# A change to a kernel

A Trainium2 kernel in raw Bass. Each change is traced through the code before it is run; then its result is given, and at the end why.

## The inputs

From the reference program:

~~~python
kernel_name = 'mk_adaln_d1_jaxref_r4_9c84b6'
~~~

The reference program's inputs, by name, type and shape:

~~~text
L0_attn_X: float32 [4, 512, 512]
L0_attn_W_in: float32 [1536, 512]
L0_attn_b_in: float32 [1536]
L0_attn_W_out: float32 [512, 512]
L0_attn_b_out: float32 [512]
L0_ffn_gate_w: float32 [64, 512]
L0_ffn_gu_w: float32 [64, 256, 512]
L0_ffn_dp_w: float32 [64, 512, 128]
L0_ffn_sh_gate_w: float32 [128, 512]
L0_ffn_sh_up_w: float32 [128, 512]
L0_ffn_sh_down_w: float32 [512, 128]
L0_ffn_sh_gate1_w: float32 [1, 512]
L0_c: float32 [4, 512]
L0_wmod: float32 [512, 3072]
~~~

## The kernel

This version passes the check below. Parts that the changes do not touch are left out, as marked.

~~~python
from contextlib import ExitStack
import numpy as np
import concourse.bass as bass
from concourse import mybir
ALU = mybir.AluOpType
ACT = mybir.ActivationFunctionType
F32 = mybir.dt.float32
BF16 = mybir.dt.bfloat16
I32 = mybir.dt.int32
U32 = mybir.dt.uint32
P = 128
BATCH = 4
SEQ = 512
D = 512
KC = D // P
TPB = SEQ // P
TOKENS = BATCH * SEQ
TILES = TOKENS // P
ROT = D // 2
HALF = ROT // 2
EXPERTS = 64
TOPK = 8
INNER = 128
EV = EXPERTS + 1
GU = 2 * INNER
WROW = KC * GU + D
WSLOTS = 4
SLOT_COLS = TOKENS // P
PAD_ID = TOKENS
ROWS = TOKENS + P
EXPERT_TILES = TOKENS * TOPK // P + EXPERTS
FLAT = TILES + EXPERT_TILES
ROUND = 4
SHARED_ROUNDS = TILES // ROUND
ROUNDS = FLAT // ROUND
DUMMY_COL = EV * SLOT_COLS
NMOD = 6
MODC = NMOD * KC
LN_EPS = 1e-5
NEG = -3.0e38
C_ID, C_TRI, C_TRI65, C_IOTA, C_FLAT = 0, 128, 256, 256 + EV, 256 + EV + EXPERTS
C_TOK = C_FLAT + FLAT
CONSTS = C_TOK + TILES
class Tally:
    def __init__(self, sem, start=0):
        self.sem, self.start, self.n = sem, start, 0
    def mark(self, ins):
        ins.then_inc(self.sem, 1)
        self.n += 1
        return self.start + self.n
def build(nc, x_in, w_in, b_col, b_row, w_out, bout_col, gates, experts, c_t, w_mod, tables, rope_rows,
          rope_cols, out):
    slots = nc.dram_tensor("slot_table", [P * EXPERTS * SLOT_COLS, 2], I32)
    h2_rows = nc.dram_tensor("h2_rows", [ROWS, D], F32)
    acc = [nc.dram_tensor(f"ffn_sum{i}", [ROWS, D], F32) for i in range(2)]
    mod_rows = nc.dram_tensor("mod_rows", [MODC * BATCH, P], F32)
    ctx = ExitStack()
    with ctx:
        def sb(name, shape, dt=F32):
            return ctx.enter_context(nc.sbuf_tensor(name, shape, dt))
        def sem(name):
            return ctx.enter_context(nc.semaphore(name))
# ... lines 63 to 65 left out
        region = [front[:, i * 2048:(i + 1) * 2048] for i in range(6)]
# ... lines 67 to 74 left out
        wqkv = sb("wqkv", [P, KC * 3 * D])
# ... lines 76 to 82 left out
        xn = sb("xn", [P, TPB, D])
        h2 = sb("h2", [P, TPB, D])
        h2T = sb("h2T", [P, KC, SEQ])
# ... lines 86 to 140 left out
        place = sb("place", [P, TPB, TOPK], I32)
        pay = sb("pay", [P, TPB, TOPK, 2], I32)
        zero8 = sb("zero8", [P, TOPK])
        zrow = sb("zrow", [P, D])
        count_f = sb("count_f", [EV, 1])
        count_i = sb("count_i", [EV, 1], I32)
        tiles_i = sb("tiles_i", [EV, 1], I32)
        tiles_f = sb("tiles_f", [EV, 1])
        col_step = sb("col_step", [EV, 1])
        cum = sb("cum", [EV, 1])
        past = sb("past", [EV, FLAT])
        plan_f = sb("plan_f", [1, 3, FLAT])
        plan_w = sb("plan_w", [1, 2, FLAT], I32)
        plan = sb("plan", [1, 3, FLAT], I32)
        cum_i = sb("cum_i", [1, EV], I32)
        xg = [xn[:, i, :] for i in range(4)]
        ids = [sb(f"ids{i}", [P, 2], I32) for i in range(4)]
        xT = [h2T[:, 2 + i, :].rearrange("p (k t) -> p k t", k=KC) for i in range(2)]
        act = [sb(f"act{i}", [P, INNER]) for i in range(2)]
        inter = [sb(f"inter{i}", [P, INNER]) for i in range(2)]
        iT = [sb(f"iT{i}", [P, P]) for i in range(2)]
        yb = [h2T[:, i, :] for i in range(2)]
        fa = [region[0].rearrange("p (i d) -> p i d", i=TPB), region[1].rearrange("p (i d) -> p i d", i=TPB)]
        fb = [region[2].rearrange("p (i d) -> p i d", i=TPB), region[3].rearrange("p (i d) -> p i d", i=TPB)]
        bank = [ctx.enter_context(nc.psum_tensor(f"bank{i}", [P, 512], F32)) for i in range(8)]
        s_const = sem("s_const")
        s_small = sem("s_small")
        s_wmod = sem("s_wmod")
        s_x0 = sem("s_x0")
        s_xrest = sem("s_xrest")
        s_win = sem("s_win")
# ... lines 172 to 218 left out
        s_tpC = sem("s_tpC")
# ... lines 220 to 225 left out
        s_rk = sem("s_rk")
        s_place = sem("s_place")
        s_cnt = sem("s_cnt")
        s_ntile = sem("s_ntile")
        s_cum = sem("s_cum")
        s_past = sem("s_past")
        s_flat = sem("s_flat")
        s_plan = sem("s_plan")
        s_w = sem("s_w")
        s_xs = [sem(f"s_xs{i}") for i in range(4)]
        s_xg = [sem(f"s_xg{i}") for i in range(4)]
        s_ids = sem("s_ids")
        s_T = sem("s_T")
        s_xT = sem("s_xT")
        s_G = sem("s_G")
        s_sl = sem("s_sl")
        s_in = sem("s_in")
        s_I = sem("s_I")
        s_iT = sem("s_iT")
        s_d = sem("s_d")
        s_y = sem("s_y")
        s_ss = [sem("s_ss0"), sem("s_ss1")]
        s_sc = [sem("s_sc0"), sem("s_sc1")]
        s_fl = [sem("s_fl0"), sem("s_fl1")]
        s_fs = sem("s_fs")
        s_fm = sem("s_fm")
        s_fo = sem("s_fo")
        s_out = sem("s_out")
        x_view = x_in.rearrange("(b i p) d -> b p i d", i=TPB, p=P)
        out_view = out.rearrange("(b i p) d -> b p i d", i=TPB, p=P)
        x_tiles = x[:, :].rearrange("p (g d) -> p g d", g=TILES)
        h2_view = h2_rows[0:TOKENS, :].rearrange("(b i p) d -> b p i d", i=TPB, p=P)
        h2_tile = h2_rows[0:TOKENS, :].rearrange("(g p) d -> g p d", p=P)
        acc_tile = [a[0:TOKENS, :].rearrange("(g p) d -> g p d", p=P) for a in acc]
        acc_view = [a[0:TOKENS, :].rearrange("(b i p) d -> b p i d", i=TPB, p=P) for a in acc]
        mod_view = mod_rows[:, :].rearrange("(m c b) f -> m b c f", m=NMOD, b=BATCH)
        ex_view = experts
        def x_at(g):
            return x[:, bass.ds(g * D, D)]
        def mod_row(m, b):
            v = mod_view[m, bass.ds(b, 1), :, :].rearrange("o c f -> (o c) f")
            return v.unsqueeze(0).to_broadcast([P, KC, P])
        def apart(eng):
            eng.nop(nofuse=True)
        block = ctx.enter_context(nc.Block())
        @block.sync
        def _(sp):
# ... lines 273 to 292 left out
            def load_rows_a(b):
                for m in range(3):
                    sp.dma_start(rows_a[:, m, :].rearrange("p (c f) -> p c f", c=KC), mod_row(m, b)).then_inc(s_rows_a, 16)
            def load_rows_b(b):
                for m in range(2):
                    sp.dma_start(rows_b[:, m, :].rearrange("p (c f) -> p c f", c=KC), mod_row(3 + m, b)).then_inc(s_rows_b, 16)
# ... lines 299 to 310 left out
            load_rows_a(1)
            def round_sp(b, last):
                sp.wait_ge(s_h2, TPB * (b + 1))
                apart(sp)
                sp.dma_start(h2_view[bass.ds(b, 1)].rearrange("o p i d -> (o p) i d"), h2[:, :, :]).then_inc(s_h2w, 16)
                if not last:
                    load_rows_b(b + 1)
# ... lines 318 to 323 left out
            def load_w(e):
                slot = wqkv[:, bass.ds((e & (WSLOTS - 1)) * WROW, WROW)] if not isinstance(e, int) else \
                    wqkv[:, (e % WSLOTS) * WROW:(e % WSLOTS + 1) * WROW]
                sp.dma_start(slot, ex_view[bass.ds(e, 1)].rearrange("o p w -> (o p) w")).then_inc(s_w, 16)
            sp.wait_ge(s_q, KC * BATCH)
            sp.wait_ge(s_kv, 2 * TPB * BATCH)
            for e in range(WSLOTS):
                if e:
                    sp.wait_ge(s_w, 16 * e)
                load_w(e)
            sp.wait_ge(s_h2w, 16 * BATCH)
            sp.wait_ge(s_zero, 48)
            def load_shared(t, s):
                if not (isinstance(t, int) and t < 4):
                    sp.wait_ge(s_T, t - 3)
                    apart(sp)
                sp.dma_start(xg[s], h2_tile[bass.ds(t, 1)].rearrange("o p d -> (o p) d")).then_inc(s_xs[s], 16)
            def store_shared(t, s):
                sp.wait_ge(s_y, t + 1)
                apart(sp)
                sp.dma_start(acc_tile[0][bass.ds(t, 1)].rearrange("o p d -> (o p) d"), yb[s % 2]).then_inc(s_ss[s % 2], 16)
            load_shared(0, 0)
            load_shared(1, 1)
            load_shared(2, 2)
            load_shared(3, 3)
            with sp.Fori(0, SHARED_ROUNDS - 1) as r:
                for s in range(ROUND):
                    store_shared(r * ROUND + s, s)
                    load_shared(r * ROUND + s + 4, s)
            for s in range(ROUND):
                store_shared(TILES - ROUND + s, s)
            sp.wait_ge(s_plan, 2)
            with sp.Fori(WSLOTS, EV) as e:
                done = sp.value_load(cum_i[0:1, bass.ds(e - WSLOTS, 1)], min_val=0, max_val=FLAT)
                sp.wait_ge(s_d, done)
                apart(sp)
                sp.wait_ge(s_w, 16 * e)
                apart(sp)
                load_w(e)
            def load_sums(b):
                if b >= 2:
                    sp.wait_ge(s_fo, TPB * (b - 1))
                sp.dma_start(fa[b % 2], acc_view[0][b]).then_inc(s_fl[b % 2], 16)
                sp.dma_start(fb[b % 2], acc_view[1][b]).then_inc(s_fl[b % 2], 16)
            sp.wait_ge(s_sc[0], 16 * (EXPERT_TILES // 2))
            sp.wait_ge(s_sc[1], 16 * (EXPERT_TILES // 2))
            load_sums(0)
            load_sums(1)
# ... lines 372 to 378 left out
        def _(pool):
# ... lines 380 to 384 left out
            PRES = 2 * TPB
            def residual(b):
                t = Tally(s_pres, PRES * b + 1)
                for i in range(TPB):
# ... lines 389 to 399 left out
                    apart(pool)
                    pool.tensor_tensor(g, g, pool_t, ALU.add).then_inc(s_res, 1)
            def finish_h2(b):
                for i in range(TPB):
                    pool.wait_ge(s_h2m, TPB * b + i + 1)
                    pool.tensor_tensor(h2[:, i, :], h2[:, i, :], rows_b[:, 1, :], ALU.add).then_inc(s_h2, 1)
            def scatter(b):
                for i in range(TPB):
                    pool.wait_ge(s_place, TPB * b + i + 1)
                    apart(pool)
                    for k in range(TOPK):
                        pool.indirect_dma_start(
                            out=slots[:, :], out_offset=bass.IndirectOffsetOnAxis(ap=place[:, i, k:k + 1], axis=0),
                            in_=pay[:, i, k, :], in_offset=None).then_inc(s_scat, 16)
            residual(0)
            pool.wait_ge(s_prefill, 16)
            residual(1)
            finish_h2(0)
            scatter(0)
            with pool.Fori(1, BATCH - 1) as b:
                residual(b + 1)
                finish_h2(b)
                scatter(b)
            finish_h2(BATCH - 1)
            scatter(BATCH - 1)
            pool.wait_ge(s_scat, 16 * TOPK * TILES)
            pool.dma_start(tbl[:, SLOT_COLS:EV * SLOT_COLS, :], slots[:, :].rearrange("(p c) w -> p c w", p=P)).then_inc(s_tbl, 16)
            pool.wait_ge(s_tbl, 16)
            pool.wait_ge(s_plan, 2)
            def gather(t, r, s):
                col = pool.value_load(plan[0:1, 0, bass.ds(t, 1)], min_val=0, max_val=DUMMY_COL)
                if not (isinstance(t, int) and t < TILES + 4):
                    pool.wait_ge(s_sc[s % 2], 32 * (r - SHARED_ROUNDS) + 16 * (s // 2) - 16)
                pool.tensor_copy(ids[s][:, :], tbl[:, bass.ds(col, 1), :].rearrange("p o w -> p (o w)")).then_inc(s_ids, 1)
                pool.wait_ge(s_ids, t - TILES + 1)
                pool.wait_ge(s_T, t - 3)
                apart(pool)
                pool.indirect_dma_start(
                    out=xg[s], out_offset=None, in_=h2_rows[:, :],
                    in_offset=bass.IndirectOffsetOnAxis(ap=ids[s][:, 0:1], axis=0)).then_inc(s_xg[s], 16)
            def add_rows(t, r, s):
                pool.wait_ge(s_y, t + 1)
                if not (isinstance(t, int) and t < TILES + 2):
                    pool.wait_ge(s_sc[s % 2], 32 * (r - SHARED_ROUNDS) + 16 * (s // 2))
                apart(pool)
                pool.indirect_dma_start(
                    out=acc[s % 2][:, :], out_offset=bass.IndirectOffsetOnAxis(ap=ids[s][:, 0:1], axis=0),
                    in_=yb[s % 2], in_offset=None, compute_op=ALU.add).then_inc(s_sc[s % 2], 16)
            gather(TILES, SHARED_ROUNDS, 0)
            gather(TILES + 1, SHARED_ROUNDS, 1)
            pool.wait_ge(s_ss[0], 16 * (TILES // 2))
            pool.wait_ge(s_ss[1], 16 * (TILES // 2))
            def round_pool(r, last=False):
                for s in range(ROUND):
                    n = s + 2
                    if not (last and n >= ROUND):
                        gather(r * ROUND + n, r + n // ROUND, n % ROUND)
                    add_rows(r * ROUND + s, r, s)
            round_pool(SHARED_ROUNDS)
            with pool.Fori(SHARED_ROUNDS + 1, ROUNDS - 1) as r:
                round_pool(r)
            round_pool(ROUNDS - 1, last=True)
            for g in range(TILES):
                b, i = divmod(g, TPB)
                pool.wait_ge(s_fl[b % 2], 32 * (b // 2 + 1))
                pool.tensor_tensor(fa[b % 2][:, i, :], fa[b % 2][:, i, :], fb[b % 2][:, i, :], ALU.add).then_inc(s_fs, 1)
        @block.scalar
        def _(sc):
            sc.wait_ge(s_small, 48)
            sc.activation(silu_c[:, :], cT[:, :], ACT.Silu).then_inc(s_silu, 1)
            def take_root(b, n):
                sc.wait_ge(s_var[n], b + 1)
                sc.activation(root[:, n, :], var[:, n, :], ACT.Sqrt).then_inc(s_root[n], 1)
            def norm1(b):
                take_root(b, 0)
                sc.wait_ge(s_mv, b + 1)
                if not (isinstance(b, int) and b == 0):
                    sc.wait_ge(s_tpA, KC * b)
                    sc.wait_ge(s_res, TPB * b)
                for i in range(TPB):
                    sc.activation(xn[:, i, :], x_at(b * TPB + i), ACT.Identity, bias=shift[:, i:i + 1],
                                  scale=rstd[:, i:i + 1]).then_inc(s_xn, 1)
            def attend(b):
# ... lines 483 to 486 left out
                for c in range(KC):
                    sc.wait_ge(s_tpA, KC * b + c + 1)
                    sc.activation(hT[:, c, :], bank[c % 2][:, :], ACT.Identity,
                                  bias=modc[:, bass.ds(c * BATCH + b, 1)],
                                  scale=scale_a[:, bass.ds(c * BATCH + b, 1)]).then_inc(s_hT, 1)
                for i in range(TPB):
                    sc.wait_ge(s_kro, TPB * b + i + 1)
# ... lines 494 to 505 left out
            def norm2(b):
                if not (isinstance(b, int) and b == 0):
                    sc.wait_ge(s_tpC, KC * b)
                    sc.wait_ge(s_h2w, 16 * b)
                take_root(b, 1)
                sc.wait_ge(s_mv2, b + 1)
                for i in range(TPB):
                    sc.activation(h2[:, i, :], x_at(b * TPB + i), ACT.Identity, bias=shift2[:, i:i + 1],
                                  scale=rstd2[:, i:i + 1]).then_inc(s_xn2, 1)
            def route(b):
                if not (isinstance(b, int) and b == 0):
                    sc.wait_ge(s_g, TPB * b)
                for c in range(KC):
                    sc.wait_ge(s_tpC, KC * b + c + 1)
                    sc.activation(h2T[:, c, :], bank[c % 2][:, :], ACT.Copy).then_inc(s_h2T, 1)
                if not (isinstance(b, int) and b == 0):
                    sc.wait_ge(s_place, TPB * b)
                for i in range(TPB):
                    sc.wait_ge(s_top, TPB * b + i + 1)
                    sc.activation(etop[:, i, :], topv[:, i, :], ACT.Exp, bias=ntop[:, i:i + 1],
                                  accum_out=esum[:, i:i + 1]).then_inc(s_ex, 1)
                    sc.activation(esh[:, i:i + 1], logit[:, i, 0:1], ACT.Exp, scale=-1.0).then_inc(s_ex, 1)
# ... lines 528 to 532 left out
            route(0)
            with sc.Fori(1, BATCH - 1) as b:
                norm1(b + 1)
                norm2(b)
                attend(b + 1)
                route(b)
            norm2(BATCH - 1)
            route(BATCH - 1)
            def take_x(t, s):
                sc.wait_ge(s_T, t + 1)
                if not (isinstance(t, int) and t < 2):
                    sc.wait_ge(s_G, t - 1)
                sc.activation(h2T[:, 2 + s % 2, :], bank[s % 2][:, :], ACT.Copy).then_inc(s_xT, 1)
            def silu(t, s):
                sc.wait_ge(s_G, t + 1)
                if not (isinstance(t, int) and t < 2):
                    sc.wait_ge(s_in, t - 1)
                sc.activation(act[s % 2][:, :], bank[2 + s % 2][:, 0:INNER], ACT.Silu).then_inc(s_sl, 1)
            def round_act(r, last=False):
                for s in range(ROUND):
                    if not (last and s == ROUND - 1):
                        take_x(r * ROUND + s + 1, s + 1)
                    silu(r * ROUND + s, s)
            take_x(0, 0)
            round_act(0)
            with sc.Fori(1, ROUNDS - 1) as r:
                round_act(r)
            round_act(ROUNDS - 1, last=True)
        @block.vector
        def _(ve):
            def step(t, ins):
                ve.wait_ge(t.sem, t.mark(ins))
            t0 = Tally(s_v)
            ve.memset(ones_bf[:, :], 1.0).then_inc(s_cst, 1)
# ... lines 567 to 571 left out
            def one_over_root(t, n, to):
                step(t, ve.reciprocal(to, root[:, n, :]))
                step(t, ve.tensor_tensor(corr[:, n, :], to, to, ALU.mult))
                step(t, ve.tensor_tensor(corr[:, n, :], corr[:, n, :], var[:, n, :], ALU.mult))
                step(t, ve.tensor_scalar(corr[:, n, :], corr[:, n, :], -0.5, 1.5, ALU.mult, ALU.add))
            def stats1(b):
# ... lines 578 to 587 left out
                ve.wait_ge(s_vl, c)
                ve.tensor_scalar(var[:, 0, :], mean_var[:, :, 1], LN_EPS, None, ALU.add).then_inc(s_var[0], 1)
                ve.wait_ge(s_root[0], b + 1)
                one_over_root(t, 0, rstd[:, :])
# ... lines 592 to 601 left out
            for g, to in ((ga, row[0]), (gb, row[5])):
# ... lines 603 to 606 left out
                step(t0, ve.tensor_tensor(to, mod_t[:, 2, :], mod_t[:, 1, :], ALU.mult))
            ve.tensor_scalar(scale_a[:, :], ca, 1.0, None, ALU.add).then_inc(s_modv, 1)
            step(t0, ve.tensor_tensor(mod_t[:, 0, :], boc[:, :], sa, ALU.add))
            ve.wait_ge(s_modv, 1)
# ... lines 611 to 618 left out
            VA = TPB * 6 + 4 + 5
            def attend(b):
# ... lines 621 to 641 left out
                ve.wait_ge(s_ksq, TPB * (b + 1))
                ve.tensor_scalar(var[:, 2, :], ksq[:, :], 1e-24, None, ALU.max).then_inc(s_var[2], 1)
                ve.wait_ge(s_root[2], b + 1)
                if not (isinstance(b, int) and b == 0):
# ... lines 646 to 658 left out
                ve.tensor_tensor(qT[:, 0, :], qT[:, 0, :], rope_q[0], ALU.subtract).then_inc(s_qro, 1)
                ve.tensor_tensor(qT[:, 1, :], qT[:, 1, :], rope_q[1], ALU.add).then_inc(s_qro, 1)
                ve.wait_ge(s_as, b + 1)
                ve.wait_ge(s_rows_a, 48 * (b + 1))
# ... lines 663 to 671 left out
            VB = 3 * TPB + 5
            def finish(b):
# ... lines 674 to 677 left out
                for i in range(TPB):
# ... lines 679 to 685 left out
                    step(t, ve.bn_aggr(mean_var2[:, i, :], stats2[:, i, :]))
                ve.tensor_scalar(var[:, 1, :], mean_var2[:, :, 1], LN_EPS, None, ALU.add).then_inc(s_var[1], 1)
                ve.wait_ge(s_root[1], b + 1)
                one_over_root(t, 1, rstd2[:, :])
# ... lines 690 to 692 left out
                for i in range(TPB):
                    ve.wait_ge(s_rows_b, 32 * (b + 1))
                    ve.wait_ge(s_xn2, TPB * b + i + 1)
                    ve.tensor_tensor(h2[:, i, :], h2[:, i, :], rows_b[:, 0, :], ALU.mult).then_inc(s_h2m, 1)
                assert t.n == VB
            VC = 7 * TPB + 17 * TPB + 2
            def route(b):
                t = Tally(s_vc, (VC + 1) * b)
                if not (isinstance(b, int) and b == 0):
                    ve.wait_ge(s_rk, TPB * b)
                step(t, ve.tensor_copy(seen[:, 0, :], seen[:, TPB, :]))
                if not (isinstance(b, int) and b == 0):
                    ve.wait_ge(s_scat, 16 * TOPK * TPB * b)
                ve.wait_ge(s_g, TPB * (b + 1))
                c = t.mark(ve.tensor_copy(logit[:, :, :].rearrange("p i e -> p (i e)"), bank[7][:, 0:TPB * EV]))
                ve.wait_ge(s_vc, c)
                for i in range(TPB):
                    apart(ve)
                    step(t, ve.max(topv[:, i, :], logit[:, i, 1:EV]))
                    ve.tensor_scalar(ntop[:, i:i + 1], topv[:, i, 0:1], -1.0, None, ALU.mult).then_inc(s_top, 1)
                    t.mark(ve.max_index(topi[:, i, :], topv[:, i, :], logit[:, i, 1:EV]))
                    step(t, ve.match_replace(replaced[:, i, :], topv[:, i, :], logit[:, i, 1:EV], NEG))
                    step(t, ve.tensor_tensor(mask[:, i, 1:EV], replaced[:, i, :], logit[:, i, 1:EV], ALU.not_equal))
                    step(t, ve.tensor_tensor(seen[:, i + 1, :], seen[:, i, :], mask[:, i, :], ALU.add))
                    ve.nop().then_inc(s_mask, 1)
                    t.mark(ve.tensor_copy(topif[:, i, :], topi[:, i, :]))
                    step(t, ve.tensor_copy(idx_i[:, i, :], topi[:, i, :]))
                ve.wait_ge(s_rk, TPB * (b + 1))
                step(t, ve.tensor_copy(rank_all[:, :, :].rearrange("p i e -> p (i e)"), bank[6][:, 8:8 + TPB * EV]))
                for i in range(TPB):
                    g = b * TPB + i
                    for k in range(TOPK):
                        c = t.mark(ve.scalar_tensor_tensor(
                            out=pick[:, k, :], in0=const[:, C_IOTA:C_IOTA + EXPERTS], scalar=topif[:, i, k:k + 1],
                            in1=rank_all[:, i, 1:EV], op0=ALU.is_equal, op1=ALU.mult,
                            accum_out=rank_f[:, i, k:k + 1]))
                    ve.wait_ge(s_vc, c)
                    step(t, ve.tensor_copy(rank_i[:, i, :], rank_f[:, i, :]))
                    t.mark(ve.tensor_scalar(place_r[:, i, :], rank_i[:, i, :], P - 1, 10, ALU.bitwise_and, ALU.logical_shift_left))
                    t.mark(ve.tensor_scalar(place_q[:, i, :], rank_i[:, i, :], 7, None, ALU.logical_shift_right))
                    step(t, ve.tensor_scalar(place_e[:, i, :], idx_i[:, i, :], 4, None, ALU.logical_shift_left))
                    step(t, ve.tensor_tensor(place_q[:, i, :], place_q[:, i, :], place_e[:, i, :], ALU.bitwise_or))
                    t.mark(ve.tensor_tensor(place[:, i, :], place_q[:, i, :], place_r[:, i, :], ALU.bitwise_or))
                    ve.wait_ge(s_ex, 2 * TPB * b + 2 * i + 2)
                    t.mark(ve.tensor_scalar(sh1[:, i:i + 1], esh[:, i:i + 1], 1.0, None, ALU.add))
                    step(t, ve.reciprocal(rsum[:, i:i + 1], esum[:, i:i + 1]))
                    t.mark(ve.tensor_scalar(pay[:, i, :, 0], zero8[:, :], const[:, bass.ds(C_TOK + g, 1)], None, ALU.add))
                    ve.tensor_scalar(pay[:, i, :, 1].bitcast(F32), etop[:, i, :], rsum[:, i:i + 1], None, ALU.mult).then_inc(s_gr, 1)
                    ve.wait_ge(s_gr, TPB * b + i + 1)
                    ve.reciprocal(gate_sh[:, bass.ds(g, 1)], sh1[:, i:i + 1]).then_inc(s_place, 1)
                assert t.n == VC + 1, t.n
            ve.wait_ge(s_att, 16 * 7)
# ... lines 745 to 769 left out
            t0.mark(ve.tensor_copy(cum_i[:, :], bank[6][0:1, 8:8 + EV]))
            ve.tensor_scalar(past[:, :], const[0:EV, C_FLAT:C_FLAT + FLAT], cum[:, 0:1], None, ALU.is_ge).then_inc(s_past, 1)
            ve.wait_ge(s_flat, 1)
            t0.mark(ve.tensor_tensor(plan_f[:, 0, :], bank[7][0:1, 0:FLAT], const[0:1, C_FLAT:C_FLAT + FLAT], ALU.add))
# ... lines 774 to 776 left out
            t0.mark(ve.tensor_copy(plan_w[:, 0, :], plan_f[:, 1, :]))
            step(t0, ve.tensor_scalar(plan_f[:, 2, :], plan_f[:, 1, :], 1.0, 16.0, ALU.add, ALU.mult))
            step(t0, ve.tensor_scalar(plan_w[:, 1, :], plan_w[:, 0, :], WSLOTS - 1, None, ALU.bitwise_and))
            step(t0, ve.tensor_copy(plan_f[:, 1, :], plan_w[:, 1, :]))
            step(t0, ve.tensor_scalar(plan_f[:, 1, :], plan_f[:, 1, :], float(WROW), None, ALU.mult))
            ve.tensor_copy(plan[:, 1, :], plan_f[:, 1, :]).then_inc(s_plan, 1)
            ve.tensor_copy(plan[:, 2, :], plan_f[:, 2, :]).then_inc(s_plan, 1)
            def gated(t, r, s, shared):
                ve.wait_ge(s_sl, t + 1)
                if not (isinstance(t, int) and t < 2):
                    ve.wait_ge(s_I, t - 1)
                w = gate_sh[:, bass.ds(t, 1)] if shared else ids[s][:, 1:2].bitcast(F32)
                ve.scalar_tensor_tensor(out=inter[s % 2][:, :], in0=bank[2 + s % 2][:, INNER:GU], scalar=w,
                                        in1=act[s % 2][:, :], op0=ALU.mult, op1=ALU.mult).then_inc(s_in, 1)
            def take_y(t, r, s, shared):
                ve.wait_ge(s_d, t + 1)
                if shared or (isinstance(t, int) and t < TILES + 2):
                    if not (isinstance(t, int) and t < 2):
                        ve.wait_ge(s_ss[s % 2], 32 * r + 16 * (s // 2))
                else:
                    ve.wait_ge(s_sc[s % 2], 32 * (r - SHARED_ROUNDS) + 16 * (s // 2))
                ve.tensor_copy(yb[s % 2], bank[4 + s % 2][:, :]).then_inc(s_y, 1)
            def take_inter(t, s):
                ve.wait_ge(s_I, t + 1)
                if not (isinstance(t, int) and t < 2):
                    ve.wait_ge(s_d, t - 1)
                ve.tensor_copy(iT[s % 2][:, :], bank[6 + s % 2][:, 0:P]).then_inc(s_iT, 1)
            def round_ve(r, shared, first=False):
                for s in range(ROUND):
                    t = r * ROUND + s
                    gated(t, r, s, shared)
                    if s:
                        take_y(t - 1, r, s - 1, shared)
                    elif not first:
                        take_y(t - 1, r - 1, ROUND - 1, shared or isinstance(r, int))
                    take_inter(t, s)
            round_ve(0, True, first=True)
            with ve.Fori(1, SHARED_ROUNDS) as r:
                round_ve(r, True)
            ve.wait_ge(s_tbl, 16)
            round_ve(SHARED_ROUNDS, False)
            with ve.Fori(SHARED_ROUNDS + 1, ROUNDS) as r:
                round_ve(r, False)
            take_y(FLAT - 1, ROUNDS - 1, ROUND - 1, False)
            for g in range(TILES):
                b, i = divmod(g, TPB)
                ve.wait_ge(s_fs, g + 1)
                ve.wait_ge(s_rows_g, 16 * BATCH)
                ve.tensor_tensor(fa[b % 2][:, i, :], fa[b % 2][:, i, :], rows_g[:, b, :], ALU.mult).then_inc(s_fm, 1)
                ve.wait_ge(s_fm, g + 1)
                ve.tensor_tensor(x_at(g), x_at(g), fa[b % 2][:, i, :], ALU.add).then_inc(s_fo, 1)
        @block.tensor
        def _(pe):
            pe.wait_ge(s_silu, 1)
            pe.wait_ge(s_wmod, 16 * NMOD)
            for n in range(MODC):
                for k in range(KC):
                    mm = pe.matmul(bank[0][:, n * BATCH:(n + 1) * BATCH], wmod[:, k, n * P:(n + 1) * P],
                                   silu_c[:, k * BATCH:(k + 1) * BATCH], start=(k == 0), stop=(k == KC - 1))
            mm.then_inc(s_mod, 1)
            pe.wait_ge(s_modv, 3)
            pe.wait_ge(s_const, 16)
# ... lines 839 to 841 left out
            def attend(b):
                for c in range(KC):
# ... lines 844 to 849 left out
                    for i in range(TPB):
                        if c == 0:
                            pe.wait_ge(s_xn, TPB * b + i + 1)
                        mm = pe.transpose(bank[c % 2][:, i * P:(i + 1) * P], xn[:, i, c * P:(c + 1) * P], ident)
                    mm.then_inc(s_tpA, 1)
                pe.wait_ge(s_hT, KC * (b + 1))
                for i in range(TPB):
                    for j in range(2):
                        if i or not (isinstance(b, int) and b == 0):
                            pe.wait_ge(s_kvr, 2 * TPB * b + 2 * (i - 1) + j + 1)
                        for k in range(KC):
                            mm = pe.matmul(bank[2 + j][:, :], hT[:, k, i * P:(i + 1) * P],
                                           win[:, k, (j + 1) * D:(j + 2) * D], start=(k == 0), stop=(k == KC - 1))
                        mm.then_inc(s_kv, 1)
                def queries(c):
                    if c < 2 and not (isinstance(b, int) and b == 0):
                        pe.wait_ge(s_or, TPB * b)
                    if c >= 2:
                        pe.wait_ge(s_qT, KC * b + c - 1)
                    for k in range(KC):
                        mm = pe.matmul(bank[4 + c % 2][:, :], win[:, k, c * P:(c + 1) * P], hT[:, k, :],
                                       start=(k == 0), stop=(k == KC - 1))
                    mm.then_inc(s_q, 1)
                queries(0)
                queries(1)
# ... lines 875 to 880 left out
                for c in range(KC):
                    for i in range(TPB):
                        mm = pe.matmul(bank[6][:, c:c + 1], kv[:, i, c * P:(c + 1) * P], krn[:, i:i + 1],
                                       start=(i == 0), stop=(i == TPB - 1))
                mm.then_inc(s_as, 1)
                queries(2)
                queries(3)
            def project(b):
                pe.wait_ge(s_qT, KC * (b + 1))
                pe.wait_ge(s_qro, 2 * (b + 1))
                pe.wait_ge(s_woa, KC * (b + 1))
                for i in range(TPB):
                    if i >= 2:
                        pe.wait_ge(s_or, TPB * b + i - 1)
                    for k in range(KC):
                        mm = pe.matmul(bank[4 + i % 2][:, :], qT[:, k, i * P:(i + 1) * P], woa[:, k, :],
                                       start=(k == 0), stop=(k == KC - 1))
                    mm.then_inc(s_o, 1)
            def route(b, hT_done):
                pe.wait_ge(s_h2, TPB * (b + 1))
                pe.wait_ge(s_hT, hT_done)
                if not (isinstance(b, int) and b == 0):
                    pe.wait_ge(s_top, TPB * b)
                    pe.wait_ge(s_place, TPB * b)
                for c in range(KC):
                    if c >= 2:
                        pe.wait_ge(s_h2T, KC * b + c - 1)
                    for i in range(TPB):
                        mm = pe.transpose(bank[c % 2][:, i * P:(i + 1) * P], h2[:, i, c * P:(c + 1) * P], ident)
                    mm.then_inc(s_tpC, 1)
                pe.wait_ge(s_h2T, KC * (b + 1))
                for i in range(TPB):
                    for k in range(KC):
                        mm = pe.matmul(bank[7][:, i * EV:(i + 1) * EV], h2T[:, k, i * P:(i + 1) * P], gate_w[:, k, :],
                                       start=(k == 0), stop=(k == KC - 1))
                    mm.then_inc(s_g, 1)
                for i in range(TPB):
                    pe.wait_ge(s_mask, TPB * b + i + 1)
                    o = bank[6][:, 8 + i * EV:8 + (i + 1) * EV]
                    pe.matmul(o, tri_bf[:, :], mask[:, i, :], start=True, stop=False)
                    pe.matmul(o, ones_bf[:, :], seen[:, i, :], start=False, stop=True).then_inc(s_rk, 1)
            pe.wait_ge(s_cst, 5)
            attend(0)
# ... lines 924 to 932 left out
            route(BATCH - 1, KC * BATCH)
            pe.wait_ge(s_place, TILES)
            pe.matmul(bank[6][0:EV, 0:1], seen[:, TPB, :], ones_bf[:, 0:1], start=True, stop=True).then_inc(s_cnt, 1)
            pe.wait_ge(s_ntile, 1)
            pe.matmul(bank[6][0:EV, 1:2], const[0:EV, C_TRI65:C_TRI65 + EV], tiles_f[:, :], start=True, stop=True)
            pe.matmul(bank[6][0:1, 8:8 + EV], tiles_f[:, :], const[0:EV, C_TRI65:C_TRI65 + EV],
                      start=True, stop=True).then_inc(s_cum, 1)
            pe.wait_ge(s_past, 1)
            pe.matmul(bank[7][0:1, 0:FLAT], col_step[:, :], past[:, :], start=True, stop=True)
            pe.matmul(bank[7][0:1, 256:256 + FLAT], ones1[0:EV, :], past[:, :], start=True, stop=True).then_inc(s_flat, 1)
            def turn(t, r, s, shared):
                if shared:
                    pe.wait_ge(s_xs[s], 16 * (r + 1))
                else:
                    pe.wait_ge(s_xg[s], 16 * (r - SHARED_ROUNDS + 1))
                if not (isinstance(t, int) and t < 2):
                    pe.wait_ge(s_xT, t - 1)
                for k in range(KC):
                    mm = pe.transpose(bank[s % 2][:, k * P:(k + 1) * P], xg[s][:, k * P:(k + 1) * P], ident)
                mm.then_inc(s_T, 1)
            def gate_up(t, s, w):
                pe.wait_ge(s_xT, t + 1)
                if not (isinstance(t, int) and t < 2):
                    pe.wait_ge(s_in, t - 1)
                for k in range(KC):
                    mm = pe.matmul(bank[2 + s % 2][:, 0:GU], xT[s % 2][:, k, :], wqkv[:, bass.ds(w + k * GU, GU)],
                                   start=(k == 0), stop=(k == KC - 1))
                mm.then_inc(s_G, 1)
            def down(t, s, w):
                pe.wait_ge(s_iT, t + 1)
                if not (isinstance(t, int) and t < 2):
                    pe.wait_ge(s_y, t - 1)
                pe.matmul(bank[4 + s % 2][:, :], iT[s % 2][:, :], wqkv[:, bass.ds(w + KC * GU, D)],
                          start=True, stop=True).then_inc(s_d, 1)
            def turn_inter(t, s):
                pe.wait_ge(s_in, t + 1)
                if not (isinstance(t, int) and t < 2):
                    pe.wait_ge(s_iT, t - 1)
                pe.transpose(bank[6 + s % 2][:, 0:P], inter[s % 2][:, :], ident).then_inc(s_I, 1)
            def round_pe(r, shared, first=False, last=False):
                before = 0
                if not shared:
                    before = pe.value_load(plan[0:1, 1, bass.ds(r * ROUND - 1, 1)], min_val=0, max_val=(WSLOTS - 1) * WROW)
                for s in range(ROUND):
                    t = r * ROUND + s
                    w = 0
                    if not shared:
                        w = pe.value_load(plan[0:1, 1, bass.ds(t, 1)], min_val=0, max_val=(WSLOTS - 1) * WROW)
                        need = pe.value_load(plan[0:1, 2, bass.ds(t, 1)], min_val=16, max_val=16 * EV)
                    if not (last and s == ROUND - 1):
                        turn(t + 1, r + (s + 1) // ROUND, (s + 1) % ROUND, shared and not (s == ROUND - 1 and isinstance(r, int) and r == SHARED_ROUNDS - 1))
                    if not shared:
                        pe.wait_ge(s_w, need)
                    gate_up(t, s, w)
                    if not (first and s == 0):
                        down(t - 1, (s - 1) % ROUND, before)
                    turn_inter(t, s)
                    before = w
            pe.wait_ge(s_w, 16)
            turn(0, 0, 0, True)
            round_pe(0, True, first=True)
            with pe.Fori(1, SHARED_ROUNDS - 1) as r:
                round_pe(r, True)
            round_pe(SHARED_ROUNDS - 1, True)
            pe.wait_ge(s_plan, 2)
            with pe.Fori(SHARED_ROUNDS, ROUNDS - 1) as r:
                round_pe(r, False)
            round_pe(ROUNDS - 1, False, last=True)
            w = pe.value_load(plan[0:1, 1, FLAT - 1:FLAT], min_val=0, max_val=(WSLOTS - 1) * WROW)
            down(FLAT - 1, ROUND - 1, w)
def _constants():
    c = np.zeros((P, CONSTS), np.float32)
    c[:, C_ID:C_ID + P] = np.eye(P)
    c[:, C_TRI:C_TRI + P] = np.triu(np.ones((P, P)), 1)
    c[:EV, C_TRI65:C_TRI65 + EV] = np.triu(np.ones((EV, EV)))
    c[:, C_IOTA:C_IOTA + EXPERTS] = np.arange(EXPERTS)
    c[:, C_FLAT:C_FLAT + FLAT] = np.arange(FLAT)
    c[:, C_TOK:C_TOK + TILES] = np.arange(TILES)[None, :] * P + np.arange(P)[:, None]
    inv = (1.0 / np.float32(10000.0) ** (np.arange(0, ROT, 2, dtype=np.float32) / np.float32(ROT))).astype(np.float32)
    freqs = np.arange(SEQ, dtype=np.float32)[:, None] * inv[None, :]
    cos = np.cos(freqs.astype(np.float64)).astype(np.float32)
    sin = np.sin(freqs.astype(np.float64)).astype(np.float32)
    by_row = lambda a: np.ascontiguousarray(a.reshape(TPB, P, ROT).transpose(1, 0, 2))
    rows = np.stack([by_row(np.concatenate([cos, cos], 1)), by_row(np.concatenate([-sin, sin], 1))])
    cols = np.ascontiguousarray(np.stack([cos.T, sin.T]))
    return c, rows, cols
# ... lines 1019 to 1041 left out
def kernel(**inputs):
    import concourse.bacc as _bacc
    from concourse.bass_utils import run_bass_kernel_spmd as _run
    nc = _bacc.Bacc("TRN2", target_bir_lowering=False, num_devices=1)
    arrays, args = {}, []
    for name, a in _layout(inputs).items():
        arrays[f"in_{name}"] = a
        args.append(nc.dram_tensor(f"in_{name}", a.shape, mybir.dt.from_np(a.dtype), kind="ExternalInput").ap())
    out = nc.dram_tensor("out_dram", (TOKENS, D), F32, kind="ExternalOutput").ap()
    build(nc, *args, out)
    r = _run(nc, [arrays], core_ids=[0])
    return r.results[0]["out_dram"].reshape(BATCH, SEQ, D)
~~~

## The check

Each version is built for the chip and then run in the instruction-level simulator with its race detector on. The run must end, and the outputs must be finite and agree with the reference within bounds. A version can fail by a data race, a semaphore race, a deadlock, NaN or inf, wrong values, a read of memory that it has not written, or a refusal by the build. The simulator fills memory that was never written with NaN and refuses most reads of bytes that still belong to an earlier tile.

## Change 1, to the kernel above

~~~diff
--- before.py
+++ after.py
@@ -30,8 +30,10 @@
 ROWS = TOKENS + P
 EXPERT_TILES = TOKENS * TOPK // P + EXPERTS
 FLAT = TILES + EXPERT_TILES
-ROUND = 4
+ROUND = 8
 SHARED_ROUNDS = TILES // ROUND
+AHEAD = 5
+YBUFS = 4
 ROUNDS = FLAT // ROUND
 DUMMY_COL = EV * SLOT_COLS
 NMOD = 6
@@ -153,13 +155,13 @@
         plan_w = sb("plan_w", [1, 2, FLAT], I32)
         plan = sb("plan", [1, 3, FLAT], I32)
         cum_i = sb("cum_i", [1, EV], I32)
-        xg = [xn[:, i, :] for i in range(4)]
-        ids = [sb(f"ids{i}", [P, 2], I32) for i in range(4)]
-        xT = [h2T[:, 2 + i, :].rearrange("p (k t) -> p k t", k=KC) for i in range(2)]
+        xg = [a[:, i, :] for a in (xn, h2) for i in range(TPB)]
+        ids = [sb(f"ids{i}", [P, 2], I32) for i in range(ROUND)]
+        xT = [h2T[:, i, :].rearrange("p (k t) -> p k t", k=KC) for i in range(4)]
         act = [sb(f"act{i}", [P, INNER]) for i in range(2)]
         inter = [sb(f"inter{i}", [P, INNER]) for i in range(2)]
         iT = [sb(f"iT{i}", [P, P]) for i in range(2)]
-        yb = [h2T[:, i, :] for i in range(2)]
+        yb = [region[5][:, i * D:(i + 1) * D] for i in range(YBUFS)]
         fa = [region[0].rearrange("p (i d) -> p i d", i=TPB), region[1].rearrange("p (i d) -> p i d", i=TPB)]
         fb = [region[2].rearrange("p (i d) -> p i d", i=TPB), region[3].rearrange("p (i d) -> p i d", i=TPB)]
         bank = [ctx.enter_context(nc.psum_tensor(f"bank{i}", [P, 512], F32)) for i in range(8)]
@@ -232,8 +234,8 @@
         s_flat = sem("s_flat")
         s_plan = sem("s_plan")
         s_w = sem("s_w")
-        s_xs = [sem(f"s_xs{i}") for i in range(4)]
-        s_xg = [sem(f"s_xg{i}") for i in range(4)]
+        s_xs = [sem(f"s_xs{i}") for i in range(ROUND)]
+        s_xg = [sem(f"s_xg{i}") for i in range(ROUND)]
         s_ids = sem("s_ids")
         s_T = sem("s_T")
         s_xT = sem("s_xT")
@@ -333,25 +335,20 @@
                 load_w(e)
             sp.wait_ge(s_h2w, 16 * BATCH)
             sp.wait_ge(s_zero, 48)
-            def load_shared(t, s):
-                if not (isinstance(t, int) and t < 4):
-                    sp.wait_ge(s_T, t - 3)
-                    apart(sp)
-                sp.dma_start(xg[s], h2_tile[bass.ds(t, 1)].rearrange("o p d -> (o p) d")).then_inc(s_xs[s], 16)
-            def store_shared(t, s):
+            sp.wait_ge(s_tpC, KC * BATCH)
+            def load_shared(t):
+                if t >= ROUND:
+                    sp.wait_ge(s_T, t - ROUND + 1)
+                sp.dma_start(xg[t % ROUND], h2_tile[t]).then_inc(s_xs[t % ROUND], 16)
+            def store_shared(t):
                 sp.wait_ge(s_y, t + 1)
-                apart(sp)
-                sp.dma_start(acc_tile[0][bass.ds(t, 1)].rearrange("o p d -> (o p) d"), yb[s % 2]).then_inc(s_ss[s % 2], 16)
-            load_shared(0, 0)
-            load_shared(1, 1)
-            load_shared(2, 2)
-            load_shared(3, 3)
-            with sp.Fori(0, SHARED_ROUNDS - 1) as r:
-                for s in range(ROUND):
-                    store_shared(r * ROUND + s, s)
-                    load_shared(r * ROUND + s + 4, s)
-            for s in range(ROUND):
-                store_shared(TILES - ROUND + s, s)
+                sp.dma_start(acc_tile[0][t], yb[t % YBUFS]).then_inc(s_ss[t % 2], 16)
+            for t in range(ROUND):
+                load_shared(t)
+            for t in range(TILES):
+                store_shared(t)
+                if t + ROUND < TILES:
+                    load_shared(t + ROUND)
             sp.wait_ge(s_plan, 2)
             with sp.Fori(WSLOTS, EV) as e:
                 done = sp.value_load(cum_i[0:1, bass.ds(e - WSLOTS, 1)], min_val=0, max_val=FLAT)
@@ -426,13 +423,15 @@
             pool.dma_start(tbl[:, SLOT_COLS:EV * SLOT_COLS, :], slots[:, :].rearrange("(p c) w -> p c w", p=P)).then_inc(s_tbl, 16)
             pool.wait_ge(s_tbl, 16)
             pool.wait_ge(s_plan, 2)
+            def added(r, s, back):
+                return 16 * (ROUND // 2) * (r - SHARED_ROUNDS) + 16 * (s // 2 - back // 2 + 1)
             def gather(t, r, s):
                 col = pool.value_load(plan[0:1, 0, bass.ds(t, 1)], min_val=0, max_val=DUMMY_COL)
-                if not (isinstance(t, int) and t < TILES + 4):
-                    pool.wait_ge(s_sc[s % 2], 32 * (r - SHARED_ROUNDS) + 16 * (s // 2) - 16)
+                if not (isinstance(t, int) and t < TILES + ROUND):
+                    pool.wait_ge(s_sc[s % 2], added(r, s, ROUND))
                 pool.tensor_copy(ids[s][:, :], tbl[:, bass.ds(col, 1), :].rearrange("p o w -> p (o w)")).then_inc(s_ids, 1)
                 pool.wait_ge(s_ids, t - TILES + 1)
-                pool.wait_ge(s_T, t - 3)
+                pool.wait_ge(s_T, t - ROUND + 1)
                 apart(pool)
                 pool.indirect_dma_start(
                     out=xg[s], out_offset=None, in_=h2_rows[:, :],
@@ -440,18 +439,18 @@
             def add_rows(t, r, s):
                 pool.wait_ge(s_y, t + 1)
                 if not (isinstance(t, int) and t < TILES + 2):
-                    pool.wait_ge(s_sc[s % 2], 32 * (r - SHARED_ROUNDS) + 16 * (s // 2))
+                    pool.wait_ge(s_sc[s % 2], added(r, s, 2))
                 apart(pool)
                 pool.indirect_dma_start(
                     out=acc[s % 2][:, :], out_offset=bass.IndirectOffsetOnAxis(ap=ids[s][:, 0:1], axis=0),
-                    in_=yb[s % 2], in_offset=None, compute_op=ALU.add).then_inc(s_sc[s % 2], 16)
-            gather(TILES, SHARED_ROUNDS, 0)
-            gather(TILES + 1, SHARED_ROUNDS, 1)
+                    in_=yb[s % YBUFS], in_offset=None, compute_op=ALU.add).then_inc(s_sc[s % 2], 16)
+            for n in range(AHEAD):
+                gather(TILES + n, SHARED_ROUNDS, n)
             pool.wait_ge(s_ss[0], 16 * (TILES // 2))
             pool.wait_ge(s_ss[1], 16 * (TILES // 2))
             def round_pool(r, last=False):
                 for s in range(ROUND):
-                    n = s + 2
+                    n = s + AHEAD
                     if not (last and n >= ROUND):
                         gather(r * ROUND + n, r + n // ROUND, n % ROUND)
                     add_rows(r * ROUND + s, r, s)
@@ -540,9 +539,9 @@
             route(BATCH - 1)
             def take_x(t, s):
                 sc.wait_ge(s_T, t + 1)
-                if not (isinstance(t, int) and t < 2):
-                    sc.wait_ge(s_G, t - 1)
-                sc.activation(h2T[:, 2 + s % 2, :], bank[s % 2][:, :], ACT.Copy).then_inc(s_xT, 1)
+                if not (isinstance(t, int) and t < 4):
+                    sc.wait_ge(s_G, t - 3)
+                sc.activation(h2T[:, s % 4, :], bank[s % 2][:, :], ACT.Copy).then_inc(s_xT, 1)
             def silu(t, s):
                 sc.wait_ge(s_G, t + 1)
                 if not (isinstance(t, int) and t < 2):
@@ -550,10 +549,11 @@
                 sc.activation(act[s % 2][:, :], bank[2 + s % 2][:, 0:INNER], ACT.Silu).then_inc(s_sl, 1)
             def round_act(r, last=False):
                 for s in range(ROUND):
-                    if not (last and s == ROUND - 1):
-                        take_x(r * ROUND + s + 1, s + 1)
                     silu(r * ROUND + s, s)
+                    if not (last and s >= ROUND - 2):
+                        take_x(r * ROUND + s + 2, s + 2)
             take_x(0, 0)
+            take_x(1, 1)
             round_act(0)
             with sc.Fori(1, ROUNDS - 1) as r:
                 round_act(r)
@@ -788,14 +788,13 @@
                 w = gate_sh[:, bass.ds(t, 1)] if shared else ids[s][:, 1:2].bitcast(F32)
                 ve.scalar_tensor_tensor(out=inter[s % 2][:, :], in0=bank[2 + s % 2][:, INNER:GU], scalar=w,
                                         in1=act[s % 2][:, :], op0=ALU.mult, op1=ALU.mult).then_inc(s_in, 1)
-            def take_y(t, r, s, shared):
+            def take_y(t, r, s):
                 ve.wait_ge(s_d, t + 1)
-                if shared or (isinstance(t, int) and t < TILES + 2):
-                    if not (isinstance(t, int) and t < 2):
-                        ve.wait_ge(s_ss[s % 2], 32 * r + 16 * (s // 2))
-                else:
-                    ve.wait_ge(s_sc[s % 2], 32 * (r - SHARED_ROUNDS) + 16 * (s // 2))
-                ve.tensor_copy(yb[s % 2], bank[4 + s % 2][:, :]).then_inc(s_y, 1)
+                if not isinstance(t, int) or t >= TILES + YBUFS:
+                    ve.wait_ge(s_sc[s % 2], 16 * (ROUND // 2) * (r - SHARED_ROUNDS) + 16 * (s // 2 - YBUFS // 2 + 1))
+                elif t >= YBUFS:
+                    ve.wait_ge(s_ss[s % 2], 16 * ((t - YBUFS) // 2 + 1))
+                ve.tensor_copy(yb[s % YBUFS], bank[4 + s % 2][:, :]).then_inc(s_y, 1)
             def take_inter(t, s):
                 ve.wait_ge(s_I, t + 1)
                 if not (isinstance(t, int) and t < 2):
@@ -804,20 +803,20 @@
             def round_ve(r, shared, first=False):
                 for s in range(ROUND):
                     t = r * ROUND + s
+                    before = (t - 1, r, s - 1) if s else (t - 1, r - 1, ROUND - 1)
+                    if not (first and s == 0):
+                        take_inter(t - 1, (s - 1) % ROUND)
                     gated(t, r, s, shared)
-                    if s:
-                        take_y(t - 1, r, s - 1, shared)
-                    elif not first:
-                        take_y(t - 1, r - 1, ROUND - 1, shared or isinstance(r, int))
-                    take_inter(t, s)
-            round_ve(0, True, first=True)
-            with ve.Fori(1, SHARED_ROUNDS) as r:
-                round_ve(r, True)
+                    if not (first and s == 0):
+                        take_y(*before)
+            for r in range(SHARED_ROUNDS):
+                round_ve(r, True, first=(r == 0))
             ve.wait_ge(s_tbl, 16)
             round_ve(SHARED_ROUNDS, False)
             with ve.Fori(SHARED_ROUNDS + 1, ROUNDS) as r:
                 round_ve(r, False)
-            take_y(FLAT - 1, ROUNDS - 1, ROUND - 1, False)
+            take_inter(FLAT - 1, ROUND - 1)
+            take_y(FLAT - 1, ROUNDS - 1, ROUND - 1)
             for g in range(TILES):
                 b, i = divmod(g, TPB)
                 ve.wait_ge(s_fs, g + 1)
@@ -940,8 +939,8 @@
             pe.wait_ge(s_past, 1)
             pe.matmul(bank[7][0:1, 0:FLAT], col_step[:, :], past[:, :], start=True, stop=True)
             pe.matmul(bank[7][0:1, 256:256 + FLAT], ones1[0:EV, :], past[:, :], start=True, stop=True).then_inc(s_flat, 1)
-            def turn(t, r, s, shared):
-                if shared:
+            def turn(t, r, s):
+                if isinstance(t, int) and t < TILES:
                     pe.wait_ge(s_xs[s], 16 * (r + 1))
                 else:
                     pe.wait_ge(s_xg[s], 16 * (r - SHARED_ROUNDS + 1))
@@ -955,7 +954,7 @@
                 if not (isinstance(t, int) and t < 2):
                     pe.wait_ge(s_in, t - 1)
                 for k in range(KC):
-                    mm = pe.matmul(bank[2 + s % 2][:, 0:GU], xT[s % 2][:, k, :], wqkv[:, bass.ds(w + k * GU, GU)],
+                    mm = pe.matmul(bank[2 + s % 2][:, 0:GU], xT[s % 4][:, k, :], wqkv[:, bass.ds(w + k * GU, GU)],
                                    start=(k == 0), stop=(k == KC - 1))
                 mm.then_inc(s_G, 1)
             def down(t, s, w):
@@ -979,26 +978,26 @@
                     if not shared:
                         w = pe.value_load(plan[0:1, 1, bass.ds(t, 1)], min_val=0, max_val=(WSLOTS - 1) * WROW)
                         need = pe.value_load(plan[0:1, 2, bass.ds(t, 1)], min_val=16, max_val=16 * EV)
-                    if not (last and s == ROUND - 1):
-                        turn(t + 1, r + (s + 1) // ROUND, (s + 1) % ROUND, shared and not (s == ROUND - 1 and isinstance(r, int) and r == SHARED_ROUNDS - 1))
-                    if not shared:
                         pe.wait_ge(s_w, need)
                     gate_up(t, s, w)
                     if not (first and s == 0):
+                        turn_inter(t - 1, (s - 1) % ROUND)
+                    if not (last and s >= ROUND - 2):
+                        turn(t + 2, r + (s + 2) // ROUND, (s + 2) % ROUND)
+                    if not (first and s == 0):
                         down(t - 1, (s - 1) % ROUND, before)
-                    turn_inter(t, s)
                     before = w
             pe.wait_ge(s_w, 16)
-            turn(0, 0, 0, True)
-            round_pe(0, True, first=True)
-            with pe.Fori(1, SHARED_ROUNDS - 1) as r:
-                round_pe(r, True)
-            round_pe(SHARED_ROUNDS - 1, True)
+            turn(0, 0, 0)
+            turn(1, 0, 1)
+            for r in range(SHARED_ROUNDS):
+                round_pe(r, True, first=(r == 0))
             pe.wait_ge(s_plan, 2)
             with pe.Fori(SHARED_ROUNDS, ROUNDS - 1) as r:
                 round_pe(r, False)
             round_pe(ROUNDS - 1, False, last=True)
             w = pe.value_load(plan[0:1, 1, FLAT - 1:FLAT], min_val=0, max_val=(WSLOTS - 1) * WROW)
+            turn_inter(FLAT - 1, ROUND - 1)
             down(FLAT - 1, ROUND - 1, w)
 def _constants():
     c = np.zeros((P, CONSTS), np.float32)
~~~

### Trace

1. The diff, hunk by hunk.
 - Constants: ROUND 4 to 8; new AHEAD=5 and YBUFS=4.
 - Buffers: `xg` is 8 slots (xn, h2); `ids` 8; `xT` is h2T slots 0..3; `yb` is 4 pieces of `region[5]`.
 - Semaphores: `s_xs` and `s_xg` grow to 8 each. `s_ss` and `s_sc` stay at two each.
 - SP: a new wait on `s_tpC`; the shared loads and stores are unrolled; stores read `yb[t % YBUFS]` and signal `s_ss[t % 2]`.
 - Pool: helper `added`, five gathers ahead, `yb[s % YBUFS]`.
 - ACT: `take_x` runs two ahead over four h2T slots.
 - VE: `take_inter` is moved, `take_y` is rewritten, shared rounds are unrolled.
 - PE: `turn` two ahead; `turn_inter` delayed by one tile.

2. Counts. TILES = 16, EXPERT_TILES = 128 + 64 = 192, FLAT = 208. With ROUND = 8, SHARED_ROUNDS = 2 and ROUNDS = 26, both exact. The first expert tile is t=16, slot 0. The final SP wait of 16*96 on each `s_sc` matches 96 adds per parity.

3. Are the h2 bytes free when `load_shared(4)` overwrites h2[:,0]? Their readers are the h2_rows store, closed by `sp.wait_ge(s_h2w, 16 * BATCH)`, and the PE transposes, closed by `sp.wait_ge(s_tpC, KC * BATCH)`. For h2T slots 0 and 1, `take_x(0, 0)` waits for `s_T` 1, which PE posts after its route matmuls; the Trainium skill says MATMULs complete in program order, so those reads are over.

4. `region[5]`: its earlier tenants are in left-out lines (63 to 74, attend, finish), so a later live use such as `rows_g` cannot be judged. The first `yb` write follows `s_d` 1, which follows every `h2` row of all batches. Nothing printed shows a conflict.

5. PE, ACT and VE order: can it lock? PE step t does gate_up(t), turn_inter(t-1), turn(t+2), down(t-1). ACT does silu(t), take_x(t+2). VE does take_inter(t-1), gated(t), take_y(t-1).
 - t=0: gate_up(0) needs `s_xT` 1 (take_x(0) up front); turn(2) needs `s_xT` 1.
 - t=1: turn_inter(0) needs `s_in` 1, from gated(0), which needs silu(0). Then take_inter(0) feeds down(0), whose take_y(0) follows gated(1), which needs silu(1) and so gate_up(1), already issued.
 - Middle t=10: gate_up waits for `s_in` 9, turn_inter(9) for `s_in` 10, down(9) for `s_iT` 10 and `s_y` 8. All come from earlier steps.
 - Last: turn_inter(207) and down(207) after the loop match take_inter(207) and take_y(207). No cycle.

6. Bank reuse. turn(t+2) writes bank (t+2)%2 after `s_xT` t+1, so take_x(t) has read it. gate_up(t) writes its bank after `s_in` t-1. down(t) waits for `s_y` t-1 and turn_inter(t) for `s_iT` t-1. take_x(t) overwrites an h2T slot after `s_G` t-3, so gate_up(t-4) is finished. Each is ordered.

7. Pool. gather(16) needs `s_T` 9; gather(20) needs 13; PE needs gather(16) at step t=14, when `s_T` is already 16. For u = t-16, `added(r, s, 8)` counts adds through u-8: u=8 gives 64+16*(0-4+1) = 16, correct. ids slots are reused after that same add. add_rows waits for `added(r, s, 2)`, so one add at a time is in flight on each `s_sc`.

8. Does VE's wait on `s_sc` see mixed increments? take_y at u=7 waits for 16*(3-2+1) = 32, adds 1 and 3. Add 5 on that semaphore is issued only after add 3 has reached 32. The count is clean.

9. Does the same discipline hold for `s_ss`? The lines are `sp.dma_start(acc_tile[0][t], yb[t % YBUFS]).then_inc(s_ss[t % 2], 16)` and, on VE, `ve.wait_ge(s_ss[s % 2], 16 * ((t - YBUFS) // 2 + 1))` for t from 4 to 19.
 - take_y(0..3) have no store wait at all, since each has its own buffer.
 - SP then runs store 0, load 8, store 1, load 9, store 2. Store 2 waits only for `s_y` 3; the loads between wait only for `s_T`, up to 2. No line waits for store 0.
 - So store 0 and store 2 can both be in flight, both adding to `s_ss[0]`.
 - take_y(4) then waits for `s_ss[0]` >= 16, meaning store 0 has finished reading yb[0].

10. Could queue order rescue it? Both stores come from SP. The Trainium skill's DMA page says completion is not FIFO per issuing engine, that up to 16 engines each post their own +1, and that with two DMAs in flight on one semaphore an intermediate multiple of 16 can be filled by the later one's early completions. Thus 16 may be, for instance, 10 of store 0 plus 6 of store 2, and take_y(4) would overwrite yb[0] under store 0.

11. Was this ordered before? Formerly take_y(2) waited for `s_ss[0]` >= 16, so store 2 could only follow store 0's completion: one store per semaphore at a time. Going from two to four buffers removed that chain while the parity semaphores stayed. Later trips show the same: take_y(6) waits for 32 while store 4 may be in flight with store 2. The pool's wait for 16*8 is a full count and is sound.

12. Other DMA streams: `s_xs[t % 8]` has one load in flight, because load t+8 waits for `s_T` t+1, after PE consumed load t. `s_xg[s]` likewise through `s_T` t-7. `load_w` keeps its explicit wait for the previous load. Only `s_ss` is loose.

13. Weighing. No lock, bad operand or wrong count was found in the printed lines. The unordered pair of increments on `s_ss[0]`, met first by take_y(4)'s wait for 16, is present on the static order whatever the timing. The possible overwrite of yb[0] is its consequence. The forecast is a semaphore race; the remaining doubt is whether the detector treats two stores of one SP queue as ordered.

Verdict before the run: it fails with a semaphore race (chance of passing: 14 in 100).

### Result

The version failed with a semaphore race.

~~~text
SemaphoreRace: DVE (I-3721) waits for semaphore $199 s_ss0 >= 16, which can be met by SP (I-145) (incremented it to 16) and also by SP (I-153) (incremented it to 32): on hardware the wait may pass after either.
~~~

## Trying a fix

Step 9 already found this: `s_ss0 >= 16` is the wait of DVE I-3721 in take_y(4). SP I-145, incrementing to 16, is store 0, and SP I-153, incrementing to 32, is store 2, which nothing makes wait for store 0.

~~~diff
--- before.py
+++ after.py
@@ -247,5 +247,5 @@
         s_d = sem("s_d")
         s_y = sem("s_y")
-        s_ss = [sem("s_ss0"), sem("s_ss1")]
+        s_ss = [sem(f"s_ss{i}") for i in range(YBUFS)]
         s_sc = [sem("s_sc0"), sem("s_sc1")]
         s_fl = [sem("s_fl0"), sem("s_fl1")]
@@ -343,5 +343,5 @@
             def store_shared(t):
                 sp.wait_ge(s_y, t + 1)
-                sp.dma_start(acc_tile[0][t], yb[t % YBUFS]).then_inc(s_ss[t % 2], 16)
+                sp.dma_start(acc_tile[0][t], yb[t % YBUFS]).then_inc(s_ss[t % YBUFS], 16)
             for t in range(ROUND):
                 load_shared(t)
@@ -447,6 +447,6 @@
             for n in range(AHEAD):
                 gather(TILES + n, SHARED_ROUNDS, n)
-            pool.wait_ge(s_ss[0], 16 * (TILES // 2))
-            pool.wait_ge(s_ss[1], 16 * (TILES // 2))
+            for i in range(YBUFS):
+                pool.wait_ge(s_ss[i], 16 * (TILES // YBUFS))
             def round_pool(r, last=False):
                 for s in range(ROUND):
@@ -794,5 +794,5 @@
                     ve.wait_ge(s_sc[s % 2], 16 * (ROUND // 2) * (r - SHARED_ROUNDS) + 16 * (s // 2 - YBUFS // 2 + 1))
                 elif t >= YBUFS:
-                    ve.wait_ge(s_ss[s % 2], 16 * ((t - YBUFS) // 2 + 1))
+                    ve.wait_ge(s_ss[t % YBUFS], 16 * (t // YBUFS))
                 ve.tensor_copy(yb[s % YBUFS], bank[4 + s % 2][:, :]).then_inc(s_y, 1)
             def take_inter(t, s):
~~~

Each buffer now has its own store semaphore. Store 4 follows take_y(4), which waited for store 0 at 16, so one store per semaphore is in flight. The waits for t from 4 to 19 run from 16 to 64, and Pool's 64 on each covers all 16 stores. Two more semaphores are needed. The main doubt is a second fault hidden by the first, likely in the left-out tenants of `region[5]`. Chance of passing: 82 in 100.

The patched version passed the check.

The pass confirms the repair: it cures the fault and adds no order beyond what the four-deep ring already asks for. It gives up nothing but two more semaphores, and the early stores can still overlap. The forecast's doubt about `region[5]` rests on left-out lines; the run bears out the simulated order only, and the patched version was not run on a chip. No other printed place needs mending.

## Why change 1 failed

The deciding rule is the Trainium skill's DMA page: completion is not FIFO per issuing engine, and a later DMA's early engine increments can fill the count. In the passing kernel, `take_y(2)` waited for `s_ss[0]` at 16, so store 2 followed store 0's completion. On a chip `take_y(4)` could overwrite `yb[0]` while store 0 still reads it, sending wrong rows to `acc_tile[0]` (not run).

The trace in hindsight. The forecast before the first run was right. Step 9 decided it; step 10 gave the DMA rule and step 11 the lost protection. Recounted, one line of step 5 is not exact: for t=10 it says that all the counts come from earlier steps, but `s_iT` 10 for `down(9)` comes from `take_inter(9)` in VE's step 10, which follows `turn_inter(9)` of the same PE step; that call stands before `down(9)`, so there is still no cycle. The result settles the doubt in step 13: the checker does not take the semaphore increments of two stores as ordered because both stores are on the SP queue. Step 4 leaves `region[5]` open because lines are left out; the patched version passed with the same `yb`, which bears out the simulated order only.

To carry over. When a change deepens a buffer ring that DMAs drain, check that the completion semaphores grow with it, or that each DMA still waits for the earlier ones on its semaphore, as `add_rows` does on the two `s_sc`, or that every wait takes the full count of the DMAs that can be in flight on its semaphore. If the deeper ring removes the wait that kept one DMA per semaphore in flight, an intermediate count no longer says which DMA has finished.
